# A change to a kernel

A Trainium2 kernel in raw Bass. Each change is traced through the code before it is run; then its result is given, and at the end why.

## The inputs

From the reference program:

~~~python
kernel_name = 'mk_adaln_attn_ffn_d1_seqx_r4_553b1d'
~~~

The reference program's inputs, by name, type and shape:

~~~text
x: float32 [8, 512, 256]
cond_1024: float32 [8, 256]
L0_cond_Wx: float32 [256, 256]
L0_cond_Wh: float32 [256, 256]
L0_cond_b: float32 [256]
L0_attn_A_log: float32 [64]
L0_attn_D: float32 [256]
L0_attn_C_re: float32 [256, 64]
L0_attn_C_im: float32 [256, 64]
L0_attn_log_dt: float32 [256]
L0_cond2_W_f: float32 [256, 256]
L0_cond2_b_f: float32 [256]
L0_cond2_W_i: float32 [256, 256]
L0_cond2_b_i: float32 [256]
L0_cond2_W_h: float32 [256, 256]
L0_cond2_b_h: float32 [256]
L0_ffn_router_w: float32 [256, 16]
L0_ffn_router_b: float32 [16]
L0_ffn_w_gate: float32 [16, 256, 352]
L0_ffn_w_up: float32 [16, 256, 352]
L0_ffn_w_down: float32 [16, 352, 256]
L0_ffn_sw_gate: float32 [256, 352]
L0_ffn_sw_up: float32 [256, 352]
L0_ffn_sw_down: float32 [352, 256]
~~~

## The kernel

This version passes the check below. Parts that the changes do not touch are left out, as marked.

~~~python
from contextlib import ExitStack
import concourse.bass as bass
from concourse import mybir
F32 = mybir.dt.float32
I32 = mybir.dt.int32
BF16 = mybir.dt.bfloat16
F32R = mybir.dt.float32r
ACT = mybir.ActivationFunctionType
ALU = mybir.AluOpType
AX = mybir.AxisListType
P = 128
B, S, D = 8, 512, 256
C = D // P
TB = S // P
R = B * TB
Q = 32
J = P // Q
W = D // J
G = 8
NST = 64
HB = 64
NB = S // HB
RB = B * NB
CP = 8
NCH = P // CP
IT = S // G // 2
KP = P // IT
F = 352
FT = [(0, 128), (128, 128), (256, 96)]
NE, K = 16, 2
CAP = int(-(-1.25 * B * S * K // NE))
CT = CAP // P
HALF = CAP // 2
DX = D + 2
XG = 2 * CT * DX
XGP = -(-XG // 8) * 8
EW = 2 * C * F + 3 * D
N = B * S
PIECES = NE
EPS = 1e-8
WARM = 8
GR = 2 * TB
NGR = R // GR
TURNS = [[(0, t, 6, t) for t in range(4)], [(1, t, 7, t) for t in range(4)], [(c, 4, 6, c) for c in range(2)]]
EARLY = 4
AHEAD = EARLY - 1
def build(nc, x_tok, x_steps, h0_gate, wx_d, wh_d, b_rec_d, pack_d,
          gate_w, gate_b, router_w, router_b, sh_gate, sh_up, sh_down, ex_gate, ex_up, ex_down,
          ident_d, tri_d, resets_d, iota_e_d, out):
    k_pad = nc.dram_tensor("k_pad", [D, 2 * HB], F32).ap()
    slots_in = nc.dram_tensor("slots_in", [NE * CAP, DX], F32).ap()
    with ExitStack() as ctx:
        def sb(name, shape, dt=F32):
            return ctx.enter_context(nc.sbuf_tensor(name, shape, dt))
        def sem(name):
            return ctx.enter_context(nc.semaphore(name))
# ... lines 57 to 61 left out
        h0r, a_bc, a_q, dt_q, c_q, d_k, masks, consts, iota_t, resets_t, rows_to = [pack[:, sum(sizes[:n]):sum(sizes[:n + 1])] for n in range(len(sizes))]
# ... lines 63 to 65 left out
        lam = sb("lam", [P, P])
# ... lines 67 to 81 left out
        wx = shared.enter_context(nc.sbuf_tensor("wx", [P, C, D], F32))
        wh = shared.enter_context(nc.sbuf_tensor("wh", [P, C, D], F32))
        gw = shared.enter_context(nc.sbuf_tensor("gw", [P, 3, C, D], F32))
        big = shared.enter_context(nc.sbuf_tensor("big", [P, R * D], F32))
        uT = big[:, :].rearrange("p (n k t b) -> p n k t b", n=NB, k=C, b=B)
        hidT = big[:, :].rearrange("p (c r t) -> p c r t", c=C, t=P)
        tok = shared.enter_context(nc.sbuf_tensor("tok", [P, R * DX], F32))
        u_tok = tok[:, 0:R * D].rearrange("p (c r) -> p c r", r=RB)
        hid_tok = tok[:, :].rearrange("p (r d) -> p r d", d=DX)
        hring = tok[:, 7168:7168 + 2 * G * C * B].rearrange("p (n k b) -> p n k b", n=2 * G, k=C)
        mid = shared.enter_context(nc.sbuf_tensor("mid", [P, R * D], F32))
        x1T = mid[:, :].rearrange("p (c r t) -> p c r t", c=C, t=P)
        blank = mid[:, 0:CT * DX].rearrange("p (t d) -> p t d", t=CT)
        arena = shared.enter_context(nc.sbuf_tensor("arena", [P, 11776], F32))
        def part(at, shape):
            n = 1
            for s in shape:
                n *= s
            v = arena[:, at:at + n]
            if len(shape) == 2:
                return v.rearrange("p (a b) -> p a b", a=shape[0])
            if len(shape) == 3:
                return v.rearrange("p (a b c) -> p a b c", a=shape[0], b=shape[1])
            if len(shape) == 4:
                return v.rearrange("p (a b c d) -> p a b c d", a=shape[0], b=shape[1], c=shape[2])
            return v
        tz = mid[:, :].rearrange("p (c t) -> p c t", t=HB)
        qd = part(0, [P, HB])
        pw = part(8192, [2, CP, NST])
        xc = part(9216, [2, CP, RB])
        d0 = part(10240, [2, CP, RB])
# ... lines 113 to 124 left out
        def in_mid(at):
            return mid[:, at:at + 512]
# ... lines 127 to 140 left out
        def place(name, shape, dt=F32R):
            return taken.enter_context(nc.sbuf_tensor(name, shape, dt))
        OLD = 5 * C * D
# ... lines 144 to 174 left out
        GU = 2 * C * F
        def one_back(i, z):
            return i - 1 + z, 1 - z
        def one_on(i, z):
            return i + z, 1 - z
# ... lines 180 to 183 left out
        ps = ctx.enter_context(nc.psum_tensor("ps", [P, 8, 512], F32))
# ... lines 185 to 190 left out
        (s_first, s_const, s_x, s_ps0, s_zero, s_dtm, s_dta, s_lam, s_kq, s_kqe, s_kc, s_qd, s_kmm, s_kev, s_xdone, s_hist,
         s_utr, s_uev, s_uea, s_sz, s_pa, s_pe, s_d0, s_tz, s_tmm, s_xc, s_qmm, s_x1, s_c, s_out,
         s_x1tr, s_x1ev, s_fmm, s_cmm, s_fi, s_sa, s_ic, s_ln, s_dif, s_ex, s_hid, s_htr, s_hev, s_hadd, s_lg, s_z, s_e, s_cnt, s_rank, s_idx, s_wt,
         s_sw, s_swhi, s_swlo, s_gu, s_shhi, s_shlo, s_sahi, s_salo, s_smm, s_ssil, s_sact, s_sdn, s_sacc, s_sc, s_zf,
         s_blank, s_rows, s_dest, s_xtr, s_xhi, s_xev, s_whg, s_wlg, s_whd, s_wld, s_emm, s_esil, s_eact, s_ehi, s_elo, s_edn, s_eev) = [sems[n] for n in names]
        s_xs = [sem("s_xs0"), sem("s_xs1")]
        s_kst = sem("s_kst")
        s_state = sem("s_state")
        s_late = sem("s_late")
        s_sum = [sem("s_sum0"), sem("s_sum1")]
        s_h = [sem("s_h0"), sem("s_h1")]
        s_yst = [sem("s_yst0"), sem("s_yst1")]
        s_ewg = [sem("s_ewg0"), sem("s_ewg1")]
        s_ewd = [sem("s_ewd0"), sem("s_ewd1")]
        s_xg = [sem("s_xg0"), sem("s_xg1")]
        block = ctx.enter_context(nc.Block())
        first = ((wx, wx_d), (brow, b_rec_d))
        late = ((ident, ident_d), (tri, tri_d), (h0g, h0_gate), (gw, gate_w), (gb, gate_b), (rw, router_w), (rb, router_b),
                (resets, resets_d), (iota_e, iota_e_d))
        FIRST_LOADED, LOADED, LATE = 16 * len(first), 16, 16 * len(late)
        NT = 2 * C
        LATER = (2, 3, 5, 7)
        NIN = 3 * (C + 1)
        INPUTS = {1: (0, 1), 2: (1, 3), 3: (3, 4), 4: (4, 6), 5: (6, 7), 6: (7, NIN)}
        def gate_bank(t, q):
            return (2 * t) % 6 + q if q < 2 else 2 + t
        def shared_banks(nf):
            if nf < 3 * AHEAD:
                return ((0, 1), (4, 5), (4, 5))[nf % 3]
            return nf % 2, 2 + nf % 2
        def sums_at(bank, t, o):
            if o == 0:
                at = B * (G // 2 * (t % 2) + t // 2)
                return ps[:, bank, at:at + B]
            return ps[:, LATER[2 * bank + t % 2], B * (t // 2):B * (t // 2) + B]
        def columns(j, o):
            return slice(P * o + Q * j, P * o + Q * j + Q)
        def u_out(engine, copy, half, done):
            for n in range(half, 2 * NB, 2):
                tb, bq = n // 2, n % 2
                engine.wait_ge(s_utr, n + 1)
                copy(u_tok.rearrange("p c (b t) -> p c b t", t=NB)[:, :, 4 * bq:4 * bq + 4, tb],
                     ps[:, 2 + n % 4, :].rearrange("p (b c) -> p c b", b=4)).then_inc(done, 1)
        @block.sync
        def _(sp):
# ... lines 236 to 238 left out
            sp.dma_start(xst[:, 1], x_steps[1]).then_inc(s_xs[1], 16)
            sp.wait_ge(s_zero, 1)
            sp.dma_start(k_pad[:, 0:HB].rearrange("(c p) t -> p c t", p=P), zero[:, 0:C * HB].rearrange("p (c t) -> p c t", c=C)).then_inc(s_kst, 16)
            sp.wait_ge(s_kst, 16)
            kv = k_pad[:, HB:2 * HB].rearrange("(k i c) t -> k i c t", k=C, c=KP)
            def ahead(i, z):
                sp.wait_ge(s_xdone, 2 * i + z + 1)
                sp.dma_start(xst[:, z], x_steps[bass.ds(2 * i + 2 + z, 1)].rearrange("o p k t b -> (o p) k t b")).then_inc(s_xs[z], 16)
            def kernel_home(i):
                sp.wait_ge(s_kev, i + 1)
                for k in range(C):
                    sp.dma_start(kv[k, bass.ds(i, 1)].rearrange("o c t -> (o c) t"), ksb[KP * k:KP * k + KP]).then_inc(s_kst, 16)
# ... lines 251 to 263 left out
            def toeplitz(m):
                for k in range(C):
                    sp.dma_start(tz[HB * k:HB * k + HB, bass.ds(m * CP, CP)], kt[k][:, bass.ds(m * CP, CP)]).then_inc(s_tz, 16)
            sp.wait_ge(s_zf, 16 * NE)
            with sp.Fori(PIECES + 1, IT) as i:
                ahead(i, 0)
                sp.wait_ge(s_kst, 16 * C * i + 16)
                toeplitz(i - (PIECES + 1))
                ahead(i, 1)
                kernel_home(i)
            sp.wait_ge(s_kst, 16 * C * IT + 16)
            for k in range(C):
                sp.dma_start(tz[HB * k:HB * k + HB, P - CP:P], kt[k][:, P - CP:P]).then_inc(s_tz, 16)
            sp.wait_ge(s_x1, NCH + 2)
            sp.dma_start(swg, sh_gate).then_inc(s_sw, 16)
            sp.dma_start(swu, sh_up).then_inc(s_sw, 16)
            sp.dma_start(swd, sh_down).then_inc(s_sw, 16)
            def gate_up_weights(z, e):
                sp.dma_start(gate_of(ew[:, z]), ex_gate[bass.ds(e, 1)].rearrange("o p c f -> (o p) c f")).then_inc(s_ewg[z], 16)
                sp.dma_start(up_of(ew[:, z]), ex_up[bass.ds(e, 1)].rearrange("o p c f -> (o p) c f")).then_inc(s_ewg[z], 16)
            def down_weights(z, e):
                sp.dma_start(down_of(ew[:, z]), ex_down[bass.ds(e, 1)].rearrange("o p c f -> (o p) c f")).then_inc(s_ewd[z], 16)
            def inputs(z, e):
                sp.dma_start(xg[:, z], slots_in[bass.ds(e * CAP, CAP)].rearrange("(t p) d -> p t d", p=P)).then_inc(s_xg[z], 16)
# ... lines 288 to 291 left out
            def first_sum(b):
                sp.wait_ge(s_sacc, b + 1)
                sp.wait_ge(s_hadd, b + 1)
                sp.dma_start(home[:, TB * b:TB * b + TB], xtok[:, TB * b:TB * b + TB]).then_inc(s_out, 16)
# ... lines 296 to 316 left out
        def _(pool):
            pool.memset(zero[:], 0.0).then_inc(s_zero, 1)
            pool.memset(blank, 0.0).then_inc(s_rows, 1)
            def kernel_args(i):
                d = dta_q[:, bass.ds(KP * i, KP)]
                pool.tensor_tensor(kq, d.unsqueeze(2).to_broadcast([P, KP, HB]), iota_t.unsqueeze(1).to_broadcast([P, KP, HB]), ALU.mult).then_inc(s_kq, 1)
            def power_args(m):
                pool.tensor_tensor(pw[:, m % 2], dt_q[:, CP * m:CP * m + CP].unsqueeze(2).to_broadcast([P, CP, NST]),
                                   a_bc.unsqueeze(1).to_broadcast([P, CP, NST]), ALU.mult).then_inc(s_pa, 1)
            pool.wait_ge(s_const, LOADED)
            pool.wait_ge(s_rows, 1)
            pool.tensor_copy(blank[:, :, D], rows_to[:, R:R + CT]).then_inc(s_blank, 1)
            pool.wait_ge(s_dta, 1)
            kernel_args(0)
            pool.wait_ge(s_dtm, 3)
            for m in range(2):
                power_args(m)
            pool.wait_ge(s_lam, 1)
            for m in range(2):
                pool.tensor_tensor(d0[:, m], lam[:, CP * m:CP * m + CP].unsqueeze(2).to_broadcast([P, CP, RB]),
                                   resets_t.unsqueeze(1).to_broadcast([P, CP, RB]), ALU.mult).then_inc(s_d0, 1)
            zeros = zero[:, 0:C * G * B].rearrange("p (k t b) -> p k t b", k=C, b=B)
            def keep(tb, i, half):
                group = hring[:, G * half:G * half + G][:, ::-1].rearrange("p t k b -> p k t b")
                pool.wait_ge(s_zero, 1)
                pool.wait_ge(s_h[0], 2 * G * i + G * half + G + 1)
                pool.wait_ge(s_h[1], 2 * G * i + G * half + G + 1)
                pool.tensor_tensor(uT[:, tb, :, bass.ds(i * (-2 * G) + (HB * (tb + 1) - G - G * half), G), :], group, zeros, ALU.add).then_inc(s_hist, 1)
            for tb in range(NB):
                with pool.Fori(IT // NB * tb, IT // NB * (tb + 1)) as i:
                    keep(tb, i, 0)
                    pool.wait_ge(s_zero, 1)
                    pool.wait_ge(s_kmm, i + 1)
                    pool.wait_ge(s_qd, i + 1)
                    kernel_args(i + 1)
                    keep(tb, i, 1)
            for m in range(2, NCH):
                pool.wait_ge(s_zero, 1)
                pool.wait_ge(s_tmm, m - 1)
                power_args(m)
            pool.wait_ge(s_zf, 16 * NE)
            for g in range(NGR):
                rows = slice(GR * g, GR * (g + 1))
                pool.wait_ge(s_hev, 4 * g + 4)
                pool.wait_ge(s_wt, g + 1)
                pool.tensor_copy(hid_tok[:, rows, D], rows_to[:, rows])
                for k in range(K):
                    if k >= 1:
                        pool.wait_ge(s_sc, 16 * GR * (K * g + k))
                    pool.tensor_copy(hid_tok[:, rows, D + 1], wt[:, k, rows]).then_inc(s_rows, 1)
                    pool.wait_ge(s_rows, K * g + k + 2)
                    for r in range(GR * g, GR * (g + 1)):
                        pool.indirect_dma_start(out=slots_in[:, :], out_offset=bass.IndirectOffsetOnAxis(ap=idx[:, k, r:r + 1], axis=0),
                                                in_=hid_tok[:, r, :], in_offset=None, bounds_check=NE * CAP - 1, oob_is_err=False).then_inc(s_sc, 16)
            def rows_of(i, z):
                pool.wait_ge(s_xg[z], 16 * i + 16)
                if i > 0:
                    pool.wait_ge(s_yst[z], 16 * CT * i)
                pool.wait_ge(s_zero, 1)
                pool.tensor_copy(share[:, z], xg[:, z, :, D + 1])
                pool.tensor_copy(dest[:, z], xg[:, z, :, D]).then_inc(s_dest, 1)
            def results_home(i, z):
                pool.wait_ge(s_dest, 2 * i + z + 1)
                if i + z > 0:
                    pool.wait_ge(s_yst[1 - z], 16 * CT * (i + z))
                for t in range(CT):
                    pool.wait_ge(s_eev, 10 * i + 5 * z + t + 1)
                    pool.wait_ge(s_zero, 1)
                    pool.indirect_dma_start(out=out[:, :], out_offset=bass.IndirectOffsetOnAxis(ap=dest[:, z, t:t + 1], axis=0),
                                            in_=yo[:, z, t], in_offset=None, bounds_check=N + CAP - 1, oob_is_err=True, compute_op=ALU.add).then_inc(s_yst[z], 16)
            pool.wait_ge(s_smm, 3 * B)
            pool.wait_ge(s_out, 16 * B)
# ... lines 389 to 394 left out
        def _(pe):
            pe.wait_ge(s_zero, 1)
            zero16 = zero[:].bitcast(BF16)
            def keep_up(columns):
                nc.tensor.matmul(ps[:, 6, 0:columns], zero16[:, 0:P], zero16[:, 0:columns], start=True, stop=True)
            def keep_groups_up(columns):
                for j in range(J):
                    nc.tensor.matmul(ps[Q * j:Q * j + Q, 6, 0:columns], zero16[:, 0:Q], zero16[:, 0:columns], start=True, stop=True, tile_position=(0, Q * j))
            def kernel_sums():
                for c in range(KP):
                    last = nc.tensor.matmul(ps[0:C * KP, 4, 0:HB], cblk[:, c], kq[:, c], start=c == 0, stop=c == KP - 1, skip_group_check=True, tile_position=(0, 0))
                last.then_inc(s_kmm, 1)
# ... lines 407 to 419 left out
            def state_product(bank, t, o, k, groups):
                n = bank * G + t
                for j in groups:
                    last = nc.tensor.matmul(sums_at(bank, t, o)[Q * j:Q * j + Q], wh[:, k, columns(j, o)], hring[:, (n - 1) % (2 * G), k],
                                            start=False, stop=k == C - 1, skip_group_check=True, tile_position=(0, Q * j))
                return last
# ... lines 426 to 433 left out
            def steps(i, bank):
                for t in range(G):
                    n = bank * G + t
                    pe.wait_ge(s_h[0], 2 * G * i + n + 1)
                    state_product(bank, t, 0, 0, range(J))
                    state_product(bank, t, 1, 0, range(J // 2))
                    pe.wait_ge(s_h[1], 2 * G * i + n + 1)
                    state_product(bank, t, 0, 1, range(J)).then_inc(s_sum[0], 1)
                    state_product(bank, t, 1, 0, range(J // 2, J))
                    state_product(bank, t, 1, 1, range(J)).then_inc(s_sum[1], 1)
                    for u in range(*INPUTS.get(t, (0, 0))):
                        if u == 1:
                            pe.wait_ge(s_xs[1 - bank], 16 * i + 16 + 16 * bank)
                        last = inputs_summed(1 - bank, u)
                        if u == NIN - 1:
                            last.then_inc(s_xdone, 1)
                    if n != G - 1:
                        keep_groups_up(192)
                    if n == G - 1:
                        pe.wait_ge(s_ps0, 1)
                        pe.wait_ge(s_kqe, i + 1)
                        pe.wait_ge(s_kc, i + 1)
                        kernel_sums()
            pe.wait_ge(s_state, 16)
            with pe.Fori(0, IT) as i:
                for bank in range(2):
                    steps(i, bank)
            pe.wait_ge(s_hist, 2 * IT + 2)
            pe.wait_ge(s_kev, IT)
            pe.wait_ge(s_late, LATE)
            for n in range(2 * NB):
                tb, bq = n // 2, n % 2
                if n >= 4:
                    pe.wait_ge((s_uev, s_uea)[n % 2], (n - 4) // 2 + 1)
                for b in range(4):
                    last = nc.tensor.transpose(ps[:, 2 + n % 4, b * P:(b + 1) * P], uT[:, tb].rearrange("p k t b -> p (k t) b")[:, :, 4 * bq + b], ident[:])
                last.then_inc(s_utr, 1)
            def rows_of_half(k):
                return slice(HB * k, HB * k + HB)
            def block_states(m):
                z = m % 2
                pe.wait_ge(s_pe, m + 1)
                if m >= 2:
                    pe.wait_ge(s_xc, m - 1)
                for c in range(CP):
                    for k in range(C):
                        to = ps[rows_of_half(k), z, RB * c:RB * c + RB].rearrange("p (b t) -> p b t", t=NB)[:, :, 1:NB]
                        last = nc.tensor.matmul(to, pw[rows_of_half(k), z, c], u_tok[rows_of_half(k), CP * m + c].rearrange("p (b t) -> p b t", t=NB)[:, :, 0:NB - 1],
                                                start=True, stop=True, skip_group_check=True, tile_position=(HB * k, HB * k))
                last.then_inc(s_tmm, 1)
            def to_tokens(m, c, k, odd):
                return ps[rows_of_half(odd), 2 + 2 * (m % 2) + k, 0:R * CP].rearrange("p (r c) -> p r c", c=CP)[:, :, c]
            def own_block(m):
                if m >= 2:
                    pe.wait_ge(s_x1, m + 1)
                for c in range(CP):
                    for k in range(C):
                        for odd in range(2):
                            nc.tensor.matmul(to_tokens(m, c, k, odd), tz[rows_of_half(k), CP * m + c], u_tok[rows_of_half(k), CP * m + c].rearrange("p (r e) -> p r e", e=2)[:, :, odd],
                                             start=c == 0, stop=False, skip_group_check=True, tile_position=(HB * k, HB * odd))
            def carried(m):
                pe.wait_ge(s_xc, m + 1)
                for c in range(CP):
                    for k in range(C):
                        for odd in range(2):
                            last = nc.tensor.matmul(to_tokens(m, c, k, odd), qd[rows_of_half(k), CP * m + c], xc[rows_of_half(k), m % 2, c].rearrange("p (r e) -> p r e", e=2)[:, :, odd],
                                                    start=False, stop=True, skip_group_check=True, tile_position=(HB * k, HB * odd))
                last.then_inc(s_qmm, 1)
            pe.wait_ge(s_uev, NB)
            pe.wait_ge(s_uea, NB)
            pe.wait_ge(s_sz, 1)
            block_states(0)
            pe.wait_ge(s_tz, 16 * C * NCH)
            pe.wait_ge(s_qd, IT)
            for m in range(NCH):
                if m + 1 < NCH:
                    block_states(m + 1)
                own_block(m)
                carried(m)
            def x1_turned(b):
                for c in range(C):
                    if b == 6:
                        pe.wait_ge(*((s_hev, 3), (s_idx, 1))[c])
                    elif b >= 1:
                        pe.wait_ge(s_x1ev, 2 * (b - 1) + c + 1)
                    for tb in range(TB):
                        last = nc.tensor.transpose(ps[:, 6 + c, tb * P:(tb + 1) * P], xtok[:, 4 * b + tb, c * P:(c + 1) * P], ident[:])
                    last.then_inc(s_x1tr, 1)
# ... lines 522 to 535 left out
            def logits(g):
                if 2 * g + 5 < B:
                    pe.wait_ge(s_x1ev, 2 * (2 * g + 5) + 1)
                else:
                    pe.wait_ge(s_hev, 4 * g - 1)
                pe.wait_ge(s_hid, 4 * g + 4)
                for c in range(C):
                    for j in range(J):
                        last = nc.tensor.matmul(ps[Q * j:Q * j + Q, 6, 0:GR * Q].rearrange("p (r q) -> p r q", q=Q), rw[:, c],
                                                hidT[:, c, GR * g:GR * g + GR, Q * j:Q * j + Q], start=c == 0, stop=c == C - 1,
                                                skip_group_check=True, tile_position=(0, Q * j))
                last.then_inc(s_lg, 1)
            def ranks(g):
                pe.wait_ge(s_cnt, g + 1)
                pe.wait_ge(s_hev, 4 * g + 4)
                for h in range(2):
                    last = nc.tensor.matmul(ps[:, 7, h * GR * NE:(h + 1) * GR * NE], tri[:, h], rt[g][:, 9], start=True, stop=True)
                last.then_inc(s_rank, 1)
            def gate_sum(n, q):
                b, z = n // C, n % C
                for c in range(C):
                    last = nc.tensor.matmul(ps[:, gate_bank(n % NT, q), :], gw[:, q, c, z * P:(z + 1) * P], x1T[:, c, 4 * b:4 * b + 4, :].rearrange("p r t -> p (r t)"), start=c == 0, stop=c == C - 1)
                return last
# ... lines 559 to 574 left out
            def candidate(n):
                t = n % NT
                pe.wait_ge(s_fi, 2 * (n - t) + (4 if t < 2 else 6))
                gate_sum(n, 2).then_inc(s_cmm, 1)
            def shared_gate_up(b, f):
# ... lines 580 to 606 left out
            def inputs_turned(i, z, units):
                pe.wait_ge(s_xg[z], 16 * i + 16)
                for u in units:
                    if u == 2:
                        pe.wait_ge(s_xev, 6 * i + 3 * z + 1)
                    for c, t, bank, at in TURNS[u]:
                        last = nc.tensor.transpose(ps[:, bank, at * P:(at + 1) * P], xg[:, z, t, c * P:(c + 1) * P], ident[:])
                    last.then_inc(s_xtr, 1)
# ... lines 615 to 688 left out
            def down(i, z, first, turn=None):
                pe.wait_ge(s_wld, 2 * i + z + 1)
                for t in range(CT):
                    pe.wait_ge(s_elo, 12 * i + 6 * z + (3 if (t + 1) * P <= HALF else 6))
                    if not (first and t < 2):
                        pe.wait_ge(s_eev, 10 * i + 5 * z + t - 1)
# ... lines 695 to 702 left out
            def expert(i, z, first, second, more):
                if not first:
                    gate_up(i, z, False)
                if more:
                    inputs_turned(*one_on(i, z), (0, 1))
                if first:
                    inputs_turned(*one_on(i, z), (2,))
                else:
                    down(*one_back(i, z), second, one_on(i, z) if more else None)
# ... lines 712 to 733 left out
        def _(act):
# ... lines 735 to 737 left out
            act.wait_ge(s_const, LOADED)
            nc.scalar.activation(a_bc[:], a_bc[:], ACT.Exp).then_inc(s_dtm, 1)
            nc.scalar.activation(a_q[:], a_q[:], ACT.Exp).then_inc(s_dtm, 1)
            nc.scalar.activation(dt_q[:], dt_q[:], ACT.Exp).then_inc(s_dtm, 1)
            act.wait_ge(s_dta, 1)
            nc.scalar.activation(lam[:], dta_q[:, 0:P], ACT.Exp, scale=-float(HB)).then_inc(s_lam, 1)
            def steps(i):
                for n in range(2 * G):
                    if n % G == 0:
                        act.wait_ge(s_hist, 2 * i + n // G + 1)
                    for o in range(C):
                        act.wait_ge(s_sum[o], 2 * G * i + n + 1)
                        nc.scalar.activation(hring[:, n, o], sums_at(n // G, n % G, o), ACT.Tanh).then_inc(s_h[o], 1)
                    if n in (2, 3):
                        if n == 2:
                            act.wait_ge(s_kq, i + 1)
                        half = kq[:, KP // 2 * (n - 2):KP // 2 * (n - 1)]
                        last = nc.scalar.activation(half, half, ACT.Exp)
                        if n == 3:
                            last.then_inc(s_kqe, 1)
            with act.Fori(0, IT) as i:
                steps(i)
            def powers(m):
                act.wait_ge(s_pa, m + 1)
                nc.scalar.activation(pw[:, m % 2], pw[:, m % 2], ACT.Exp, scale=consts[:, 4:5]).then_inc(s_pe, 1)
            def block_decays(m):
                act.wait_ge(s_xc, m - 1)
                for c in range(CP):
                    last = nc.scalar.activation(d0[:, m % 2, c], resets_t, ACT.Copy, scale=lam[:, CP * m + c:CP * m + c + 1])
                last.then_inc(s_d0, 1)
            powers(0)
            u_out(act, lambda to, v: nc.scalar.activation(to, v, ACT.Copy), 1, s_uea)
            powers(1)
            act.wait_ge(s_lam, 1)
            for m in range(2, NCH):
                block_decays(m)
                powers(m)
            act.preload_act_table(ACT.Sigmoid)
            def x1_out(b):
                for c in range(C):
                    act.wait_ge(s_zero, 1)
                    act.wait_ge(s_x1tr, 2 * b + c + 1)
                    nc.scalar.activation(x1T[:, c, bass.ds(TB * b, TB), :], ps[:, 6 + c, :].rearrange("p (r t) -> p r t", r=TB), ACT.Copy).then_inc(s_x1ev, 1)
            def gates(n):
                t, z = n % NT, n % C
                act.wait_ge(s_fmm, n + 1)
                if n >= NT:
                    act.wait_ge(s_hid, n - NT + 1)
                for q in range(2):
                    nc.scalar.activation(gbuf[:, t, q], ps[:, gate_bank(t, q), :], ACT.Sigmoid, bias=gb[:, q, z:z + 1]).then_inc(s_fi, 1)
            def logarithms(n):
                t = n % NT
                act.wait_ge(s_sa, n + 1)
                nc.scalar.activation(gbuf[:, t, 0], gbuf[:, t, 0], ACT.Ln, bias=consts[:, 6:7])
                nc.scalar.activation(gbuf[:, t, 2], gbuf[:, t, 2], ACT.Ln, bias=consts[:, 5:6]).then_inc(s_ln, 1)
            def exponentials(n):
                t = n % NT
                act.wait_ge(s_dif, n + 1)
                nc.scalar.activation(gbuf[:, t, 2], gbuf[:, t, 2], ACT.Exp).then_inc(s_ex, 1)
                total = gbuf[:, t, 3, 0:1]
                nc.scalar.activation(gbuf[:, t, 0, 0:S - 1], gbuf[:, t, 3, 1:S], ACT.Exp, scale=-1.0, bias=total)
                nc.scalar.activation(gbuf[:, t, 0, S - 1:S], total, ACT.Exp).then_inc(s_ex, 1)
            def hid_out(b):
                for c in range(C):
                    act.wait_ge(s_zero, 1)
                    act.wait_ge(s_htr, 2 * b + c + 1)
                    nc.scalar.activation(hid_tok[:, bass.ds(TB * b, TB), c * P:(c + 1) * P], ps[:, 6 + c, :].rearrange("p (r d) -> p r d", r=TB), ACT.Copy).then_inc(s_hev, 1)
            def route_exponentials(g):
                act.wait_ge(s_z, g + 1)
                nc.scalar.activation(rt[g][:, 2], rt[g][:, 1], ACT.Exp).then_inc(s_e, 1)
            def gate_up_out(b, f):
                nf, fw = 3 * b + f, FT[f][1]
                act.wait_ge(s_smm, nf + (1 if nf < 3 * AHEAD - 1 else 2))
                gate, up = shared_banks(nf)
                nc.scalar.activation(gate_raw[b][f][0:fw], ps[0:fw, gate, :], ACT.Copy)
                nc.scalar.activation(up_raw[b][f][0:fw], ps[0:fw, up, :], ACT.Copy).then_inc(s_gu, 1)
            act.wait_ge(s_zf, 16 * NE)
            x1_out(0)
# ... lines 816 to 837 left out
            def ahead_silu(nf):
                b, f = nf // 3, nf % 3
                fw = FT[f][1]
                act.wait_ge(s_gu, nf + 1)
                nc.scalar.activation(gate_raw[b][f][0:fw], gate_raw[b][f][0:fw], ACT.Silu).then_inc(s_ssil, 1)
            def shared_silu(nf):
                fw = FT[nf % 3][1]
                act.wait_ge(s_smm, nf + 1)
                if nf >= 3 * EARLY + 2:
                    act.wait_ge(s_salo, nf - 3 * EARLY - 1)
                elif nf >= 3 * AHEAD + 2:
                    act.wait_ge(s_sact, nf - 1)
                nc.scalar.activation(ssil[nf % 2][0:fw], ps[0:fw, shared_banks(nf)[0], :], ACT.Silu).then_inc(s_ssil, 1)
            def gate_up_hi(i, z, part):
                if part == 0:
                    act.wait_ge(s_ewg[z], 32 * i + 32)
                at = (gate_of, up_of)[part]
                last = nc.scalar.activation(at(ew_hi[:, z]), at(ew[:, z]), ACT.Copy)
                if part == 1:
                    last.then_inc(s_whg, 1)
            def down_hi(i, z, wait):
                act.wait_ge(s_ewd[z], 16 * i + 16)
                if wait:
                    act.wait_ge(s_edn, 10 * i + 5 * z - 5)
                nc.scalar.activation(down_of(ew_hi[:, z]), down_of(ew[:, z]), ACT.Copy).then_inc(s_whd, 1)
            def inputs_hi(i, z, units):
                for u in units:
                    act.wait_ge(s_xtr, 6 * i + 3 * z + u + 1)
                    c, t, bank, at = TURNS[u][0]
                    n = len(TURNS[u])
                    if u < 2:
                        ins = nc.scalar.activation(xgT_hi[:, u, 0:n * P], ps[:, bank, 0:n * P], ACT.Copy)
                    else:
                        ins = nc.scalar.activation(xgT_hi[:, :, t * P:(t + 1) * P], ps[:, bank, at * P:(at + n) * P].rearrange("p (c t) -> p c t", c=C), ACT.Copy)
                    ins.then_inc(s_xhi, 1)
            def results_out(i, z, wait, turn=None):
                act.wait_ge(s_dest, 2 * i + z + 1)
                for t in range(CT):
                    act.wait_ge(s_edn, 10 * i + 5 * z + t + 1)
                    if wait and t == 0:
                        act.wait_ge(s_yst[z], 16 * CT * i)
                    nc.scalar.activation(yo[:, z, t], ps[:, 4 + (z + t) % 2, 0:D], ACT.Copy, scale=share[:, z, t:t + 1]).then_inc(s_eev, 1)
                    if turn is not None and t == 2:
                        inputs_hi(*turn, (2,))
            def expert(i, z, first, second, third, more, last=False):
                def product_hi(m):
                    hf, f = m // 3, m % 3
                    fw = FT[f][1]
                    act.wait_ge(s_eact, 12 * i + 6 * z + m + 1)
                    nc.scalar.activation(eact_hi[z][0:fw, f, hf * HALF:(hf + 1) * HALF], eprod[0:fw, m % 2], ACT.Copy).then_inc(s_ehi, 1)
# ... lines 888 to 909 left out
            def shared_hidden_hi(b):
                if b == EARLY:
                    act.wait_ge(s_hid, 2 * B)
                nc.scalar.activation(sh_hi[b % 2][:], hidT[:, :, 4 * b:4 * b + 4, :].rearrange("p c r t -> p c (r t)"), ACT.Copy).then_inc(s_shhi, 1)
            def shared_product_hi(nf):
                b, f = nf // 3, nf % 3
                fw = FT[f][1]
                act.wait_ge(s_sact, nf + 1)
                if f == 0:
                    act.wait_ge(s_sdn, b)
                nc.scalar.activation(sact_hi[0:fw, f], ssil[nf % 2][0:fw], ACT.Copy).then_inc(s_sahi, 1)
            for nf in range(3 * AHEAD):
                ahead_silu(nf)
# ... lines 923 to 928 left out
            act.wait_ge(s_sw, 48)
            nc.scalar.activation(sw_hi[:], sw, ACT.Copy).then_inc(s_swhi, 1)
            shared_hidden_hi(EARLY)
            shared_silu(3 * AHEAD + 2)
# ... lines 933 to 961 left out
        def _(dve):
            chain = [0]
            def link(ins):
                ins.then_inc(s_c, 1)
                chain[0] = chain[0] + 1
                dve.wait_ge(s_c, chain[0])
            nc.vector.memset(ones, 1.0)
            nc.vector.memset(ps[:, 0:5], 0.0).then_inc(s_ps0, 1)
            nc.vector.memset(xc[:], 0.0).then_inc(s_hist, 2)
            dve.wait_ge(s_const, LOADED)
            for k in range(C):
                nc.vector.tensor_copy(hring[:, 2 * G - 1, k], h0r[:, k]).then_inc(s_h[k], 1)
            nc.vector.memset(spare[:, G * B:2 * G * B], 0.0).then_inc(s_x1, 2)
            dve.wait_ge(s_dtm, 3)
            nc.vector.tensor_tensor(dta_q[:], dt_q, a_q.to_broadcast([P, P + KP]), ALU.mult).then_inc(s_dta, 1)
            def kernel_states(i):
                c = c_q[:, bass.ds(KP * i, KP)]
                nc.vector.tensor_tensor(cblk, c.unsqueeze(2).to_broadcast([P, KP, C * KP]), masks, ALU.mult).then_inc(s_kc, 1)
            def decays_out(i):
                dve.wait_ge(s_kqe, i + 1)
                c = c_q[:, bass.ds(KP * i, KP)]
                nc.vector.tensor_tensor(qd[:, bass.ds(KP * i, KP)], kq, c.unsqueeze(2).to_broadcast([P, KP, HB]), ALU.mult).then_inc(s_qd, 1)
            def kernel_out(i):
                dve.wait_ge(s_kmm, i + 1)
                dve.wait_ge(s_kst, 16 * C * i + 16)
                rows = slice(0, C * KP)
                nc.vector.tensor_scalar(ksb[rows, 1:HB], ps[rows, 4, 1:HB], 1.0, None, ALU.mult)
                nc.vector.tensor_tensor(ksb[rows, 0:1], ps[rows, 4, 0:1], d_k[rows, bass.ds(i, 1)], ALU.add).then_inc(s_kev, 1)
            with dve.Fori(0, IT) as i:
                kernel_states(i)
                decays_out(i)
                kernel_out(i)
            for o in range(C):
                dve.wait_ge(s_h[o], S + 1)
            nc.vector.memset(ps[:, 0:2].rearrange("p n (c t) -> p (n c) t", t=NB)[:, :, 0], 0.0).then_inc(s_sz, 1)
            u_out(dve, lambda to, v: nc.vector.tensor_copy(to, v), 0, s_uev)
            def carry(m):
                dve.wait_ge(s_tmm, m + 1)
                dve.wait_ge(s_d0, m + 1)
                if m >= 2:
                    dve.wait_ge(s_qmm, m - 1)
                z = m % 2
                nc.vector.tensor_tensor_scan(xc[:, z].rearrange("p c r -> p (c r)"), d0[:, z].rearrange("p c r -> p (c r)"), ps[:, z, :], 0.0, ALU.mult, ALU.add).then_inc(s_xc, 1)
            def add_x(m):
                dve.wait_ge(s_qmm, m + 1)
                at = 2 + 2 * (m % 2)
                xv = xtok[:].rearrange("p r (k c) -> p k r c", k=C)[:, :, :, CP * m:CP * m + CP]
                nc.vector.tensor_tensor(xv, ps[:, at:at + 2, 0:R * CP].rearrange("p k (r c) -> p k r c", c=CP), xv, ALU.add).then_inc(s_x1, 1)
            dve.wait_ge(s_x, 16 * PIECES)
            for m in range(NCH + 1):
# ... lines 1012 to 1016 left out
            def gate_sums(n):
                t = n % NT
                dve.wait_ge(s_fi, 2 * n + 2)
                link(nc.vector.tensor_tensor(gbuf[:, t, 2], gbuf[:, t, 0], gbuf[:, t, 1], ALU.add))
                nc.vector.scalar_tensor_tensor(gbuf[:, t, 0], gbuf[:, t, 2], EPS, gbuf[:, t, 0], ALU.mult, ALU.add).then_inc(s_sa, 1)
            def input_parts(n):
                t, z = n % NT, n % C
                dve.wait_ge(s_cmm, n + 1)
                nc.vector.scalar_tensor_tensor(gbuf[:, t, 1], ps[:, gate_bank(t, 2), :], gb[:, 2, z:z + 1], gbuf[:, t, 1], ALU.add, ALU.mult).then_inc(s_ic, 1)
            def log_sums(n):
                t = n % NT
                v = lambda m: gbuf[:, t, m]
                dve.wait_ge(s_ln, n + 1)
                link(nc.vector.tensor_tensor_scan(v(3)[:, ::-1], v(0)[:, ::-1], v(2)[:, ::-1], 0.0, ALU.add, ALU.subtract))
                nc.vector.tensor_tensor(v(2), v(3), v(2), ALU.subtract).then_inc(s_dif, 1)
            def hidden(n):
                t, b, z = n % NT, n // C, n % C
                v = lambda m: gbuf[:, t, m]
                dve.wait_ge(s_ex, 2 * n + 1)
                dve.wait_ge(s_ic, n + 1)
                link(nc.vector.tensor_tensor(v(2), v(1), v(2), ALU.mult))
                link(nc.vector.tensor_tensor_scan(v(2), v(2), zeros, 0.0, ALU.add, ALU.add))
                dve.wait_ge(s_ex, 2 * n + 2)
                nc.vector.scalar_tensor_tensor(hidT[:, z, 4 * b:4 * b + 4, :].rearrange("p r t -> p (r t)"), v(0), h0g[:, z, b:b + 1], v(2), ALU.mult, ALU.add).then_inc(s_hid, 1)
            def route_logits(g):
                v = lambda m: rt[g][:, m].rearrange("p (r e) -> p r e", e=NE)
                dve.wait_ge(s_lg, g + 1)
                turned = rt[g][:, 10:12].rearrange("p m n -> p (m n)")
                link(nc.vector.transpose(turned, ps[:, 6, 0:GR * Q]))
                link(nc.vector.tensor_tensor(v(0), turned.rearrange("p (r e) -> p r e", e=Q)[:, :, 0:NE], rb[:].unsqueeze(1).to_broadcast([P, GR, NE]), ALU.add))
                link(nc.vector.tensor_reduce(sm[g][:, 0], v(0), AX.X, ALU.max))
                nc.vector.tensor_tensor(v(1), v(0), sm[g][:, 0].unsqueeze(2).to_broadcast([P, GR, NE]), ALU.subtract).then_inc(s_z, 1)
            def route_choice(g):
                v = lambda m: rt[g][:, m].rearrange("p (r e) -> p r e", e=NE)
# ... lines 1051 to 1065 left out
            def route_slots(g):
# ... lines 1067 to 1088 left out
                nc.vector.tensor_tensor(idx[:, 0:K, rows], both(7), both(14), ALU.add).then_inc(s_idx, 1)
                nc.vector.tensor_tensor(wt[:, 0:K, rows], both(12), both(9), ALU.mult).then_inc(s_wt, 1)
            def ahead_products(b):
                for f, (f0, fw) in enumerate(FT):
                    dve.wait_ge(s_ssil, 3 * b + f + 1)
                    nc.vector.tensor_tensor(sact3[b][0:fw, f], gate_raw[b][f][0:fw], up_raw[b][f][0:fw], ALU.mult).then_inc(s_sact, 1)
            def shared_product(nf):
                f, fw = nf % 3, FT[nf % 3][1]
                to = ssil[nf % 2][0:fw] if nf >= 3 * EARLY else sact3[AHEAD][0:fw, f]
                dve.wait_ge(s_ssil, nf + 1)
                nc.vector.tensor_tensor(to, ssil[nf % 2][0:fw], ps[0:fw, shared_banks(nf)[1], :], ALU.mult).then_inc(s_sact, 1)
            def shared_sum(b):
                dve.wait_ge(s_sdn, b + 1)
                if b >= EARLY:
                    dve.wait_ge(s_hadd, b + 1)
                for q in range(2):
                    last = nc.vector.tensor_tensor(xtok[:, 4 * b + 2 * q:4 * b + 2 * q + 2, :], ps[:, 4 + q, :].rearrange("p (r d) -> p r d", r=2), xtok[:, 4 * b + 2 * q:4 * b + 2 * q + 2, :], ALU.add)
                last.then_inc(s_sacc, 1)
            def shared_hidden_lo(b):
                dve.wait_ge(s_shhi, b - EARLY + 1)
                nc.vector.tensor_tensor(sh_lo[b % 2][:], hidT[:, :, 4 * b:4 * b + 4, :].rearrange("p c r t -> p c (r t)"), sh_hi[b % 2][:].bitcast(F32), ALU.subtract).then_inc(s_shlo, 1)
            def add_hidden(b):
                if b < EARLY:
                    dve.wait_ge(s_sacc, b + 1)
                dve.wait_ge(s_hev, 2 * b + 2)
                rows = slice(TB * b, TB * (b + 1))
                nc.vector.tensor_tensor(xtok[:, rows], xtok[:, rows], hid_tok[:, rows, 0:D], ALU.add).then_inc(s_hadd, 1)
# ... lines 1116 to 1137 left out
            def shared_product_lo(nf):
                f, fw = nf % 3, FT[nf % 3][1]
                dve.wait_ge(s_sahi, nf - 3 * EARLY + 1)
                nc.vector.tensor_tensor(sact_lo[0:fw, f], ssil[nf % 2][0:fw], sact_hi[0:fw, f].bitcast(F32), ALU.subtract).then_inc(s_salo, 1)
# ... lines 1142 to 1159 left out
            def gate_up_lo(i, z, part):
                if part == 0:
                    dve.wait_ge(s_whg, 2 * i + z + 1)
                at = (gate_of, up_of)[part]
                last = nc.vector.tensor_tensor(at(ew_lo[z]), at(ew[:, z]), at(ew_hi[:, z]).bitcast(F32), ALU.subtract)
                if part == 1:
                    last.then_inc(s_wlg, 1)
            def down_lo(i, z):
                dve.wait_ge(s_whd, 2 * i + z + 1)
                nc.vector.tensor_tensor(down_of(ew_lo[z]), down_of(ew[:, z]), down_of(ew_hi[:, z]).bitcast(F32), ALU.subtract).then_inc(s_wld, 1)
            def inputs_lo(i, z, units):
                for u in units:
                    tiles = TURNS[u]
                    dve.wait_ge(s_xhi, 6 * i + 3 * z + u + 1)
                    c, t, bank, at = tiles[0]
                    n = len(tiles)
                    if u < 2:
                        ins = nc.vector.tensor_tensor(xgT_lo[:, u, 0:n * P], ps[:, bank, 0:n * P], xgT_hi[:, u, 0:n * P].bitcast(F32), ALU.subtract)
                    else:
                        ins = nc.vector.tensor_tensor(xgT_lo[:, :, t * P:(t + 1) * P], ps[:, bank, at * P:(at + n) * P].rearrange("p (c t) -> p c t", c=C),
                                                      xgT_hi[:, :, t * P:(t + 1) * P].bitcast(F32), ALU.subtract)
                    ins.then_inc(s_xev, 1)
            def expert(i, z, first, more, last=False):
                def product_lo(m):
                    hf, f = m // 3, m % 3
                    fw = FT[f][1]
                    dve.wait_ge(s_ehi, 12 * i + 6 * z + m + 1)
                    at = slice(hf * HALF, (hf + 1) * HALF)
                    nc.vector.tensor_tensor(eact_lo[z][0:fw, f, at], eprod[0:fw, m % 2], eact_hi[z][0:fw, f, at].bitcast(F32), ALU.subtract).then_inc(s_elo, 1)
# ... lines 1189 to 1235 left out
def kernel(x, cond_1024, L0_cond_Wx, L0_cond_Wh, L0_cond_b, L0_attn_A_log, L0_attn_D, L0_attn_C_re, L0_attn_C_im,
# ... lines 1237 to 1243 left out
    def rows(w):
        return np.asarray(w).reshape(C, P, -1).transpose(1, 0, 2)
    def down(w):
        w = np.asarray(w)
        w = np.concatenate([w, np.zeros((3 * P - F, D), f32)])
        return w.reshape(3, P, D).transpose(1, 0, 2)
# ... lines 1250 to 1259 left out
    consts = np.zeros((P, 8), f32)
# ... lines 1261 to 1267 left out
    pack = (rows(cond.T), np.broadcast_to(a_log, (P, NST)), np.tile(a_log, C), np.concatenate([np.repeat(dt.reshape(C, P), HB, 0), over], 1),
# ... lines 1269 to 1296 left out
    args = [nc.dram_tensor(n, a.shape, mybir.dt.from_np(a.dtype), kind="ExternalInput").ap() for n, a in arrays.items()]
    out = nc.dram_tensor("out", [N + CAP, D], F32, kind="ExternalOutput").ap()
# ... lines 1299 to 1302 left out
~~~

## The check

Each version is built for the chip and then run in the instruction-level simulator with its race detector on. The run must end, and the outputs must be finite and agree with the reference within bounds. A version can fail by a data race, a semaphore race, a deadlock, NaN or inf, wrong values, a read of memory that it has not written, or a refusal by the build. The simulator fills memory that was never written with NaN and refuses most reads of bytes that still belong to an earlier tile. The race detector takes semaphore waits and drains, with what follows from them, as order. Queue order serves between TensorE's matmuls and transposes, except in the row-tile case below; on another engine it does not order a compute instruction's write after an earlier compute instruction's read, whatever the distance. It also counts as data races, when nothing orders them, two engines on one PSUM bank and 32-partition quadrant, reads included; two matmuls from different row tiles of one tiling mode into one bank and quadrant; and two Pool instructions in which different Q7 cores both read or both write the same 16 partitions, the cores being counted from each operand's start partition. A wait on an engine's compute instruction covers its earlier compute instructions. Most reads of SBUF or PSUM bytes last written under another tensor's name are refused, padding included.

## Change 1, to the kernel above

~~~diff
--- before.py
+++ after.py
@@ -197,6 +197,8 @@
         s_kst = sem("s_kst")
         s_state = sem("s_state")
         s_late = sem("s_late")
+        s_own = sem("s_own")
+        s_slot_tz = [sem("s_slot_tz0"), sem("s_slot_tz1")]
         s_sum = [sem("s_sum0"), sem("s_sum1")]
         s_h = [sem("s_h0"), sem("s_h1")]
         s_yst = [sem("s_yst0"), sem("s_yst1")]
@@ -211,6 +213,7 @@
         NT = 2 * C
         LATER = (2, 3, 5, 7)
         NIN = 3 * (C + 1)
+        SLOTS = NB
         INPUTS = {1: (0, 1), 2: (1, 3), 3: (3, 4), 4: (4, 6), 5: (6, 7), 6: (7, NIN)}
         def gate_bank(t, q):
             return (2 * t) % 6 + q if q < 2 else 2 + t
@@ -273,7 +276,13 @@
                 kernel_home(i)
             sp.wait_ge(s_kst, 16 * C * IT + 16)
             for k in range(C):
-                sp.dma_start(tz[HB * k:HB * k + HB, P - CP:P], kt[k][:, P - CP:P]).then_inc(s_tz, 16)
+                sp.dma_start(tz[HB * k:HB * k + HB, P - CP:P], kt[k][:, P - CP:P]).then_inc(s_slot_tz[k], 16)
+            sp.wait_ge(s_tz, 16 * C * (NCH - 1))
+            for z in range(2):
+                sp.wait_ge(s_slot_tz[z], 16)
+            for m in range(2, NCH):
+                sp.wait_ge(s_own, m - 1)
+                sp.dma_start(tz[:, CP * (m % 2):CP * (m % 2) + CP], tz[:, CP * m:CP * m + CP]).then_inc(s_slot_tz[m % 2], 16)
             sp.wait_ge(s_x1, NCH + 2)
             sp.dma_start(swg, sh_gate).then_inc(s_sw, 16)
             sp.dma_start(swu, sh_up).then_inc(s_sw, 16)
@@ -331,10 +340,12 @@
             pool.wait_ge(s_dtm, 3)
             for m in range(2):
                 power_args(m)
+            def block_decays(m):
+                pool.tensor_tensor(d0[:, m % 2], lam[:, CP * m:CP * m + CP].unsqueeze(2).to_broadcast([P, CP, RB]),
+                                   resets_t.unsqueeze(1).to_broadcast([P, CP, RB]), ALU.mult).then_inc(s_d0, 1)
             pool.wait_ge(s_lam, 1)
             for m in range(2):
-                pool.tensor_tensor(d0[:, m], lam[:, CP * m:CP * m + CP].unsqueeze(2).to_broadcast([P, CP, RB]),
-                                   resets_t.unsqueeze(1).to_broadcast([P, CP, RB]), ALU.mult).then_inc(s_d0, 1)
+                block_decays(m)
             zeros = zero[:, 0:C * G * B].rearrange("p (k t b) -> p k t b", k=C, b=B)
             def keep(tb, i, half):
                 group = hring[:, G * half:G * half + G][:, ::-1].rearrange("p t k b -> p k t b")
@@ -354,6 +365,8 @@
                 pool.wait_ge(s_zero, 1)
                 pool.wait_ge(s_tmm, m - 1)
                 power_args(m)
+                pool.wait_ge(s_xc, m)
+                block_decays(m)
             pool.wait_ge(s_zf, 16 * NE)
             for g in range(NGR):
                 rows = slice(GR * g, GR * (g + 1))
@@ -470,46 +483,54 @@
                 last.then_inc(s_utr, 1)
             def rows_of_half(k):
                 return slice(HB * k, HB * k + HB)
-            def block_states(m):
-                z = m % 2
-                pe.wait_ge(s_pe, m + 1)
-                if m >= 2:
-                    pe.wait_ge(s_xc, m - 1)
+            def block_states(z):
                 for c in range(CP):
                     for k in range(C):
                         to = ps[rows_of_half(k), z, RB * c:RB * c + RB].rearrange("p (b t) -> p b t", t=NB)[:, :, 1:NB]
-                        last = nc.tensor.matmul(to, pw[rows_of_half(k), z, c], u_tok[rows_of_half(k), CP * m + c].rearrange("p (b t) -> p b t", t=NB)[:, :, 0:NB - 1],
+                        last = nc.tensor.matmul(to, pw[rows_of_half(k), z, c], u_tok[rows_of_half(k), CP * z + c].rearrange("p (b t) -> p b t", t=NB)[:, :, 0:NB - 1],
                                                 start=True, stop=True, skip_group_check=True, tile_position=(HB * k, HB * k))
                 last.then_inc(s_tmm, 1)
-            def to_tokens(m, c, k, odd):
-                return ps[rows_of_half(odd), 2 + 2 * (m % 2) + k, 0:R * CP].rearrange("p (r c) -> p r c", c=CP)[:, :, c]
-            def own_block(m):
-                if m >= 2:
-                    pe.wait_ge(s_x1, m + 1)
+            def to_tokens(z, c, k, odd):
+                return ps[rows_of_half(odd), 2 + 2 * z + k, 0:R * CP].rearrange("p (r c) -> p r c", c=CP)[:, :, c]
+            def own_block(z):
                 for c in range(CP):
                     for k in range(C):
                         for odd in range(2):
-                            nc.tensor.matmul(to_tokens(m, c, k, odd), tz[rows_of_half(k), CP * m + c], u_tok[rows_of_half(k), CP * m + c].rearrange("p (r e) -> p r e", e=2)[:, :, odd],
-                                             start=c == 0, stop=False, skip_group_check=True, tile_position=(HB * k, HB * odd))
-            def carried(m):
-                pe.wait_ge(s_xc, m + 1)
+                            last = nc.tensor.matmul(to_tokens(z, c, k, odd), tz[rows_of_half(k), CP * z + c], u_tok[rows_of_half(k), CP * z + c].rearrange("p (r e) -> p r e", e=2)[:, :, odd],
+                                                    start=c == 0, stop=False, skip_group_check=True, tile_position=(HB * k, HB * odd))
+                last.then_inc(s_own, 1)
+            def carried(z):
                 for c in range(CP):
                     for k in range(C):
                         for odd in range(2):
-                            last = nc.tensor.matmul(to_tokens(m, c, k, odd), qd[rows_of_half(k), CP * m + c], xc[rows_of_half(k), m % 2, c].rearrange("p (r e) -> p r e", e=2)[:, :, odd],
+                            last = nc.tensor.matmul(to_tokens(z, c, k, odd), qd[rows_of_half(k), CP * z + c], xc[rows_of_half(k), z, c].rearrange("p (r e) -> p r e", e=2)[:, :, odd],
                                                     start=False, stop=True, skip_group_check=True, tile_position=(HB * k, HB * odd))
                 last.then_inc(s_qmm, 1)
+            def stand():
+                nc.tensor.matmul(ps[0:Q, 6, 0:B], zero16[:, 0:Q], zero16[:, 0:B], start=True, stop=True, tile_position=(0, 0))
             pe.wait_ge(s_uev, NB)
-            pe.wait_ge(s_uea, NB)
-            pe.wait_ge(s_sz, 1)
+            pe.wait_ge(s_uea, SLOTS)
+            pe.wait_ge(s_xc, 1)
+            pe.wait_ge(s_pe, 1)
             block_states(0)
-            pe.wait_ge(s_tz, 16 * C * NCH)
+            pe.wait_ge(s_tz, 16 * C * (NCH - 1))
             pe.wait_ge(s_qd, IT)
-            for m in range(NCH):
-                if m + 1 < NCH:
-                    block_states(m + 1)
-                own_block(m)
-                carried(m)
+            with pe.Fori(0, NCH // 2) as i:
+                for z in range(2):
+                    m = 2 * i + z
+                    pe.wait_ge(s_x1, m + 1)
+                    pe.wait_ge(s_slot_tz[z], 16 * i + 16)
+                    stand()
+                    own_block(z)
+                    pe.wait_ge(s_pe, m + 2)
+                    pe.wait_ge(s_xc, m + 1)
+                    pe.wait_ge(s_uea, 2 * m + SLOTS - 1)
+                    stand()
+                    block_states(1 - z)
+                    pe.wait_ge(s_xc, m + 2)
+                    pe.wait_ge(s_uea, 2 * m + SLOTS - 2)
+                    stand()
+                    carried(z)
             def x1_turned(b):
                 for c in range(C):
                     if b == 6:
@@ -759,19 +780,24 @@
                 steps(i)
             def powers(m):
                 act.wait_ge(s_pa, m + 1)
-                nc.scalar.activation(pw[:, m % 2], pw[:, m % 2], ACT.Exp, scale=consts[:, 4:5]).then_inc(s_pe, 1)
-            def block_decays(m):
-                act.wait_ge(s_xc, m - 1)
-                for c in range(CP):
-                    last = nc.scalar.activation(d0[:, m % 2, c], resets_t, ACT.Copy, scale=lam[:, CP * m + c:CP * m + c + 1])
-                last.then_inc(s_d0, 1)
+                nc.scalar.activation(pw[:, m % 2], pw[:, m % 2], ACT.Exp, scale=consts[:, 4:5]).then_inc(s_pe, 2 if m == NCH - 1 else 1)
+            def steps_to_slot(m):
+                act.wait_ge(s_own, m - 1)
+                to = CP * (m % 2)
+                nc.scalar.activation(u_tok[:, to:to + CP], u_tok[:, CP * m:CP * m + CP], ACT.Copy).then_inc(s_uea, 1)
+            def decays_to_slot(m):
+                act.wait_ge(s_qmm, m - 1)
+                to = CP * (m % 2)
+                nc.scalar.activation(qd[:, to:to + CP], qd[:, CP * m:CP * m + CP], ACT.Copy).then_inc(s_uea, 2 if m == NCH - 1 else 1)
             powers(0)
             u_out(act, lambda to, v: nc.scalar.activation(to, v, ACT.Copy), 1, s_uea)
             powers(1)
-            act.wait_ge(s_lam, 1)
+            act.wait_ge(s_uev, NB)
+            act.wait_ge(s_qd, IT)
             for m in range(2, NCH):
-                block_decays(m)
                 powers(m)
+                steps_to_slot(m)
+                decays_to_slot(m)
             act.preload_act_table(ACT.Sigmoid)
             def x1_out(b):
                 for c in range(C):
@@ -993,7 +1019,7 @@
                 kernel_out(i)
             for o in range(C):
                 dve.wait_ge(s_h[o], S + 1)
-            nc.vector.memset(ps[:, 0:2].rearrange("p n (c t) -> p (n c) t", t=NB)[:, :, 0], 0.0).then_inc(s_sz, 1)
+            nc.vector.memset(ps[:, 0:2].rearrange("p n (c t) -> p (n c) t", t=NB)[:, :, 0], 0.0).then_inc(s_xc, 1)
             u_out(dve, lambda to, v: nc.vector.tensor_copy(to, v), 0, s_uev)
             def carry(m):
                 dve.wait_ge(s_tmm, m + 1)
~~~

### Trace

1. Hunks in order.
 - New semaphores `s_own` and `s_slot_tz[0..1]`; `SLOTS = NB` = 8.
 - SP: the tail tz DMAs now raise `s_slot_tz[k]`. SP then waits on `s_tz` 480 and both slots, and for m = 2..15 copies tz block m to slot m%2 (in `mid`) after `s_own` m-1.
 - Pool: `block_decays(m)` for d0 becomes a function, used for m = 0, 1 and then, after `s_xc` m, for m = 2..15.
 - PE: block_states, own_block and carried take a slot z. A `Fori(0, 8)` runs m = 2i+z, with `stand()` on bank 6, quadrant 0.
 - Act: `block_decays` is removed; `steps_to_slot` (u_tok) and `decays_to_slot` (qd) are added, raising `s_uea`. `s_pe` and `s_uea` rise by 2 at m = 15.
 - DVE: the memset of the t=0 columns in banks 0 and 1 raises `s_xc` instead of `s_sz`.

2. `s_xc` shift. The memset makes it 1, and carry(m) brings it to m+2.
 - Pool's `pool.wait_ge(s_xc, m)` means carry(m-2) is done, the last reader of d0[m%2].
 - PE before block_states for block m+1 waits for m+1, which is carry(m-1), the last reader of bank 1-z. For m = 0 the value 1 is the memset itself.
 - `pe.wait_ge(s_xc, m + 2)` before carried is carry(m), the writer of xc[z].
 - The old `s_sz` wait is replaced by `pe.wait_ge(s_xc, 1)`. Carry(0) sees the memset columns through `s_tmm`. All increments come from DVE in order.

3. `s_uea`. Act's `u_out` gives 8. steps_to_slot(m) then reaches 2m+5 and decays_to_slot(m) reaches 2m+6; m = 15 ends at 37.
 - Block m+1's states wait for 2m+7, which is steps_to_slot(m+1): m=1 gives 9 = steps(2), m=7 gives 21 = steps(8).
 - Carried(m) waits for 2m+6, which is decays(m): m=2 gives 10.
 - For m=0 the values 7 and 6, and for m=1 the value 8, are already met, and blocks 0 and 1 lie in place.
 - At m=15 the wait is 37. Can it be reached? decays(15) adds 2, taking 35 to 37, and it needs only `s_qmm` 14, carried(13). It is reached.

4. `s_pe`. powers(m) makes m+1, the last one 17. PE waits for m+2, so m=15 needs 17, which the increment of 2 supplies.

5. Does a slot copy overwrite something still being read? steps_to_slot(m) waits `s_own` m-1, so own_block(m-2) is finished. block_states of block m-2 came earlier on PE, in trip m-3, so the same wait covers it; carried does not read u_tok. decays_to_slot(m) waits `s_qmm` m-1, carried(m-2), the only PE reader of qd. The tz DMA waits `s_own` m-1, after the only PE reader of tz. All three are held.

6. Do the copies read finished sources? The Trainium skill states that a same-engine read after write is unsafe without a semaphore on VectorE, so Act's own u_out writes deserve a chain. steps_to_slot(2) waits `s_own` 1, which comes from a matmul issued after `pe.wait_ge(s_uea, SLOTS)`; all eight Act copies are therefore complete. DVE's halves are held by `act.wait_ge(s_uev, NB)`, and qd by `act.wait_ge(s_qd, IT)`. A later write to the same slot follows PE's wait on the earlier copy, so write after write is ordered too.

7. tz counts. `toeplitz(i - 17)` for i = 17..31 is 15 calls of two DMAs: 480 = 16·2·15, which matches both new waits. Block 120..127 comes from the tail DMAs, one per slot semaphore.
 - SP waits for both before copying, so the source of m=15 has landed.
 - PE needs 16i+16. Slot 0 takes the tail and m = 2, 4, .., 14, giving 128; slot 1 takes the tail and m = 3, .., 15, giving 128. The last trip, i=7, needs 128.
 - Can two DMAs in flight mix on one semaphore? The skill warns that partial increments of two DMAs can fill a count. DMA m=4 is issued only after own_block(2), which waited for 32 on slot 0, so DMA m=2 was complete. The mixing question closes there.

8. PSUM. own_block(m) waits `s_x1` m+1. The spare memset gives 2 and add_x(m) brings m+3, so m+1 is add_x(m-2), the previous reader of banks 2+2z and 3+2z. Row tile k writes bank 2+2z+k in both own_block and carried, so different row tiles stay in different banks; block_states puts row tile k in partition half k. `start=c == 0` clears the bits of a bank and quadrant once, later c overwrite their own columns, and carried adds. The block_states call now placed between touches only banks 0 and 1. `stand()` uses bank 6, which neither DVE nor Act reads in this phase; its operand `zero16` is already used on PE for keep_groups_up.

9. The seventeenth block_states, at m=15. It writes bank 0 from pw[0] and u_tok slot 0, both holding block 14, so it is finite and never read. Carry(14) is done (`s_xc` 16), and DVE's carry(15) reads bank 1. Could a later phase overwrite pw or u_tok under it? The weight DMAs wait `s_x1` 18, which needs carried(15), later on PE than this extra call. Act's x1_out waits `s_x1tr`, also after it. Those PE waits on both slots and on `s_uea` also cover the DMAs' reads of `mid` and Act's reads of tok before x1T and hid_tok are written.

10. Deadlock, trip m on PE. `s_x1` m+1 needs add_x(m-2): carried(m-2) and carry(m-1), whose states were done in trip m-2. The tz DMA needs own(m-2). powers(m+1) needs power_args(m+1), hence `s_tmm` m, met by the states of block m-1. Pool's preceding block_decays(m) needs `s_xc` m, carry(m-2). steps(m+1) needs own(m-1); decays(m) needs carried(m-2). Carry(m) needs `s_d0` m+1, block_decays(m). Every dependency points to an earlier trip or an earlier call of the trip. The DVE loop body that orders carry and add_x is left out; either usual order satisfies these counts.

11. Pool and legality. d0 on Pool is SBUF only, with the operands already used for m = 0, 1, and all start at partition 0, so the cores stay on their own partitions. Removing Act's `s_lam` wait leaves no Act reader of lam in that loop. The tz copy is a plain SBUF to SBUF DMA on SP with dim 0 as partitions. Blocks of 8×64 floats give the same shape on both sides, and z selects slot m%2 everywhere.

12. Weighing. No fault was met. The riskiest new access is the overwrite of u_tok slot m%2 by Act while PE runs ahead; `act.wait_ge(s_own, m - 1)` closes it, together with `pe.wait_ge(s_uea, 2 * m + SLOTS - 1)` for the reader. The remaining risk lies in the unseen lines. The forecast is that the version passes.

Verdict before the run: it passes the check (chance of passing: 89 in 100).

### Result

The version passed the check. It also gave the right result on a Trainium2 chip.

## Why change 1 passed

A near version failed with a semaphore race:

~~~text
SemaphoreRace: PE (I-2245) waits for semaphore $123 s_tz >= 528, which can be met by SP (I-213) (incremented it to 528) and also by SP (I-215) (incremented it to 544): on hardware the wait may pass after either.
~~~

From that version to this one:

~~~diff
--- before.py
+++ after.py
@@ -199,4 +199,5 @@
         s_late = sem("s_late")
         s_own = sem("s_own")
+        s_slot_tz = [sem("s_slot_tz0"), sem("s_slot_tz1")]
         s_sum = [sem("s_sum0"), sem("s_sum1")]
         s_h = [sem("s_h0"), sem("s_h1")]
@@ -276,9 +277,11 @@
             sp.wait_ge(s_kst, 16 * C * IT + 16)
             for k in range(C):
-                sp.dma_start(tz[HB * k:HB * k + HB, P - CP:P], kt[k][:, P - CP:P]).then_inc(s_tz, 16)
-            sp.wait_ge(s_tz, 16 * C * NCH)
+                sp.dma_start(tz[HB * k:HB * k + HB, P - CP:P], kt[k][:, P - CP:P]).then_inc(s_slot_tz[k], 16)
+            sp.wait_ge(s_tz, 16 * C * (NCH - 1))
+            for z in range(2):
+                sp.wait_ge(s_slot_tz[z], 16)
             for m in range(2, NCH):
                 sp.wait_ge(s_own, m - 1)
-                sp.dma_start(tz[:, CP * (m % 2):CP * (m % 2) + CP], tz[:, CP * m:CP * m + CP]).then_inc(s_tz, 16)
+                sp.dma_start(tz[:, CP * (m % 2):CP * (m % 2) + CP], tz[:, CP * m:CP * m + CP]).then_inc(s_slot_tz[m % 2], 16)
             sp.wait_ge(s_x1, NCH + 2)
             sp.dma_start(swg, sh_gate).then_inc(s_sw, 16)
@@ -504,4 +507,6 @@
                                                     start=False, stop=True, skip_group_check=True, tile_position=(HB * k, HB * odd))
                 last.then_inc(s_qmm, 1)
+            def stand():
+                nc.tensor.matmul(ps[0:Q, 6, 0:B], zero16[:, 0:Q], zero16[:, 0:B], start=True, stop=True, tile_position=(0, 0))
             pe.wait_ge(s_uev, NB)
             pe.wait_ge(s_uea, SLOTS)
@@ -509,5 +514,5 @@
             pe.wait_ge(s_pe, 1)
             block_states(0)
-            pe.wait_ge(s_tz, 16 * C * NCH)
+            pe.wait_ge(s_tz, 16 * C * (NCH - 1))
             pe.wait_ge(s_qd, IT)
             with pe.Fori(0, NCH // 2) as i:
@@ -515,15 +520,15 @@
                     m = 2 * i + z
                     pe.wait_ge(s_x1, m + 1)
-                    pe.wait_ge(s_tz, 16 * m + 16 * (C * NCH - 1))
-                    pe.wait_ge(s_zero, 1)
+                    pe.wait_ge(s_slot_tz[z], 16 * i + 16)
+                    stand()
                     own_block(z)
                     pe.wait_ge(s_pe, m + 2)
                     pe.wait_ge(s_xc, m + 1)
                     pe.wait_ge(s_uea, 2 * m + SLOTS - 1)
-                    pe.wait_ge(s_zero, 1)
+                    stand()
                     block_states(1 - z)
                     pe.wait_ge(s_xc, m + 2)
                     pe.wait_ge(s_uea, 2 * m + SLOTS - 2)
-                    pe.wait_ge(s_zero, 1)
+                    stand()
                     carried(z)
             def x1_turned(b):
~~~

The easiest place to break is PE's wait for a copied tz block while the next copy is already in flight. In the near version both slots shared `s_tz`. The tail brings it to 512, so `pe.wait_ge(s_tz, 16 * m + 16 * (C * NCH - 1))` asks for 528 at m=2. SP issues copy 2 after `s_own` 1 and copy 3 after `s_own` 2. PE meets that wait after own_block(1), the states of block 2 and carried(1), and nothing holds copy 3 until copy 2 has landed, so both copies can be outstanding. The message says the wait for 528 can be met by I-213 (528) and by I-215 (544); SP waits for 512 before its first copy, so these are copies 2 and 3.

The Trainium skill's DMA page gives the rule: two DMAs in flight on one semaphore can fill a count before the first has landed, so each in-flight slot needs its own.

Here `.then_inc(s_slot_tz[m % 2], 16)` keeps the slots apart. PE waits `16 * i + 16`, 32 for m=2. The next user of slot 0, copy 4, is held by `sp.wait_ge(s_own, m - 1)` at 3, the increment of own_block(2), which itself waited for 32. Thus copy 2 has landed before copy 4 is issued. The tail DMAs likewise get one semaphore each, and both must reach 16 before any copy is issued.

The trace in hindsight. The forecast was right. Step 7 decided it: it asked whether two DMAs could mix on one semaphore and closed it with copy 4 held behind own_block(2). Its 480, 32 and 128 recount correctly, as do 37 in step 3 and 17 in step 4. Step 5 is false at one edge: "in trip m-3" gives trip -1 for m=2, while block 0's states run before the loop; the ordering still holds. Step 10 rested on the left-out DVE loop, whose order the result settles only for the simulator's run and the reported chip run. Step 12 ranked the u_tok overwrite as riskiest, though the near version broke at the tz wait.

To carry over. To carry over: when a loop of DMAs fills alternating slots and a reader waits by count for each DMA by itself, not for the total of those in flight, check that the next DMA on that same semaphore is issued only after the reader's wait for the previous one has passed, or after a wait that shows the previous one has landed; if neither holds, add such a wait or give each slot its own semaphore.
